# A change to a kernel

A Trainium2 kernel in Tile. Each change is traced through the code before it is run; then its result is given, and at the end why.

## The inputs

The reference program's inputs, by name, type and shape:

~~~text
L0_attn_hidden_states: float32 [8, 256, 256]
L0_attn_Wq: float32 [2048, 256]
L0_attn_Wk: float32 [2048, 256]
L0_attn_Wv: float32 [2048, 256]
L0_attn_Wg: float32 [2048, 256]
L0_attn_Wo: float32 [256, 2048]
L0_attn_Ws1: float32 [16, 256]
L0_attn_Ws2: float32 [1024, 16]
L0_attn_bs2: float32 [1024]
L0_attn_g_norm_weight: float32 [128]
L0_ffn_gate_W_packed: int32 [2048, 128]
L0_ffn_gate_scales: float32 [2048, 8]
L0_ffn_up_W_packed: int32 [2048, 128]
L0_ffn_up_scales: float32 [2048, 8]
L0_ffn_down_W_packed: int32 [256, 1024]
L0_ffn_down_scales: float32 [256, 64]
~~~

## The kernel

This version passes the check below.

~~~python
from contextlib import ExitStack
import numpy as np
import concourse.bass as bass
import concourse.tile as tile
from concourse import mybir
from concourse._compat import with_exitstack
from concourse.masks import make_identity, make_upper_triangular
F32 = mybir.dt.float32
I32 = mybir.dt.int32
AF = mybir.ActivationFunctionType
ALU = mybir.AluOpType
AX = mybir.AxisListType
PSUM = bass.MemoryType.PSUM
P = 128
B, T, D = 8, 256, 256
H, DK, M = 16, 128, 64
MLP = 2048
NTOK = B * T
G = 512
NG = NTOK // G
TC = G // P
EPS = 1e-5
CLAMP = 32.0
SCALE = DK ** -0.5
GELU_C = 0.7978845608028654
GELU_A = 0.044715
POS = {
    "scores": (0.0, 0.04),
    "turn": 0.07,
    "logits": 0.15,
    "softmax": 0.26,
    "weights": (0.19, 0.22),
    "low": 0.2,
    "states": 0.29,
    "outputs": (0.3, 0.36),
    "back": (0.6, 0.66),
    "close": (0.1, 0.25),
    "rope": (0.36, 0.45, 0.54, 0.63),
    "vg": (0.45, 0.55, 0.75, 0.88),
}
NORMS = {1: 1, 3: 2, 5: 3}
LAST = [1.8, 2.0]
DUE = [3, 6, 6, 7, 8, 9, 10, 11, 12, 12, 13, 14, 15, 16, 17, 18, 18, 19, 20, 21, 22, 23, 24]
@with_exitstack
def layer_kernel(ctx: ExitStack, tc: tile.TileContext, a: dict, out: bass.AP):
    nc = tc.nc
    const = ctx.enter_context(tc.tile_pool(name="const", bufs=1))
    ps_p = ctx.enter_context(tc.tile_pool(name="ps", bufs=8, space=PSUM))
    ln = ctx.enter_context(tc.tile_pool(name="ln", bufs=1))
    ff = ctx.enter_context(tc.tile_pool(name="ff", bufs=2))
    de = ctx.enter_context(tc.tile_pool(name="de", bufs=1))
    aw = ctx.enter_context(tc.tile_pool(name="aw", bufs=1))
    p1 = ctx.enter_context(tc.tile_pool(name="p1", bufs=1))
    p2 = ctx.enter_context(tc.tile_pool(name="p2", bufs=2))
    chains = []
    held = {}
    def need(*gens):
        while any(c in chains for c in gens):
            tick()
    def tick():
        for c in list(chains):
            if next(c, chains) is chains:
                chains.remove(c)
    def new(pool, shape, tag, bufs=1, dtype=F32):
        users = held.setdefault(tag, [])
        if len(users) >= bufs:
            need(*users[-bufs])
        t = pool.tile(shape, dtype, tag=tag, name=tag, bufs=bufs)
        users.append([])
        at_tag[id(t)] = t, users[-1]
        return t
    at_tag = {}
    def chain(gen, *tiles):
        chains.append(gen)
        for t in tiles:
            at_tag[id(t)][1].append(gen)
        return gen
    def bank():
        return new(ps_p, [P, 512], "ps", 8)
    res = const.tile([P, NTOK // P, D], F32, tag="res", name="res")
    xT = const.tile([P, 2, NTOK], F32, tag="xT", name="xT")
    ident = const.tile([P, P], F32, tag="ident", name="ident")
    mask = const.tile([P, 3 * P], F32, tag="mask", name="mask")
    tri, ones = mask[:, 0:P], mask[:, P : 2 * P]
    nhalf = const.tile([P, TC], F32, tag="nhalf", name="nhalf")
    cos = const.tile([P, T], F32, tag="cos", name="cos")
    sin = const.tile([P, T], F32, tag="sin", name="sin")
    w_s1 = const.tile([P, 2, 64], F32, tag="w_s1", name="w_s1")
    w_s2 = const.tile([64, H * M], F32, tag="w_s2", name="w_s2")
    one_at = const.tile([64, 1], F32, tag="one_at", name="one_at")
    gw = const.tile([P, 1], F32, tag="gw", name="gw")
    w_o = const.tile([P, H, D], F32, tag="w_o", name="w_o")
    w_gate = const.tile([P, 2, MLP], F32, tag="w_gate", name="w_gate")
    w_up = const.tile([P, 2, MLP], F32, tag="w_up", name="w_up")
    w_down = const.tile([P, 2, MLP], F32, tag="w_down", name="w_down")
    w_dn = w_down.rearrange("p n (c d) -> p (n c) d", d=D)
    steps = [(g, hp) for g in range(NG) for hp in range(H // 2)]
    N = len(steps)
    wts = {}
    def load_x(g):
        nc.sync.dma_start(
            out=res[:, g * TC : (g + 1) * TC, :],
            in_=a["x"][g * G : (g + 1) * G, :].rearrange("(i p) d -> p i d", p=P),
        )
    def load_w(n, k):
        if n < N:
            w = aw.tile([P, 2, 2, 2 * DK], F32, tag=f"wts{k}", name=f"wts{k}")
            nc.sync.dma_start(out=w, in_=a["wqkvg"][steps[n][1]][:, k : k + 2])
            wts[n, k] = w
    load_x(0)
    nc.sync.dma_start(out=w_s1.rearrange("p c f -> p (c f)"), in_=a["ws1"])
    nc.sync.dma_start(out=one_at, in_=a["one_at"])
    for r in (0, 32):
        nc.sync.dma_start(out=w_s2[r : r + 16, :], in_=a["ws2"])
        nc.sync.dma_start(out=w_s2[r + 16 : r + 17, :], in_=a["bs2"])
    load_w(0, 0)
    nc.sync.dma_start(out=cos, in_=a["cos"])
    nc.sync.dma_start(out=sin, in_=a["sin"])
    load_w(0, 2)
    make_identity(nc, ident)
    nc.gpsimd.memset(ones, 1.0)
    make_upper_triangular(nc, mask[:, 0:P])
    make_upper_triangular(nc, mask[:, 2 * P : 3 * P])
    nc.gpsimd.memset(nhalf, -0.5)
    ctx.enter_context(tc.manual_schedule())
    normed = {}
    def norm(g):
        st = ln.tile([P, TC, 6], F32, tag="st", name="st")
        mv = ln.tile([P, TC, 2], F32, tag="mv", name="mv")
        rstd = ln.tile([P, TC], F32, tag="rstd", name="rstd")
        for i in range(TC):
            nc.vector.bn_stats(st[:, i, :], res[:, g * TC + i, :])
            nc.vector.bn_aggr(mv[:, i, :], st[:, i, :])
        nc.vector.tensor_scalar(rstd, mv[:, :, 1], EPS, None, ALU.add)
        nc.gpsimd.tensor_tensor(rstd, rstd, nhalf, ALU.pow)
        yield
        for h in (0, 2):
            xn = ln.tile([P, 2, D], F32, tag="xn", name="xn")
            for i in range(2):
                nc.vector.tensor_scalar(
                    xn[:, i, :], res[:, g * TC + h + i, :], mv[:, h + i, 0:1],
                    rstd[:, h + i : h + i + 1], ALU.subtract, ALU.mult,
                )
            yield
            ps = bank()
            for c in range(2):
                for i in range(2):
                    nc.tensor.transpose(
                        ps[:, (2 * c + i) * P : (2 * c + i + 1) * P], xn[:, i, c::2], ident
                    )
            t = g * G + h * P
            nc.scalar.copy(xT[:, :, t : t + 2 * P], ps.rearrange("p (c t) -> p c t", c=2))
            yield
    LD, CH = 512, 256
    packed = {}
    parts = []
    def load_packed(m):
        if m < 12:
            pk = new(de, [P, LD], "pk", 2, I32)
            sc = new(de, [P, LD], "sc", 2)
            nc.sync.dma_start(out=pk, in_=a["codes"][m])
            nc.sync.dma_start(out=sc, in_=a["scales"][m])
            packed[m] = pk, sc
    def decode_next():
        m, o = len(parts) // 2, len(parts) % 2 * CH
        if o == 0:
            load_packed(m + 1)
        q, w = m // 3, (w_gate, w_up, w_down)[m % 3]
        pks, scs = packed[m]
        pk, sc = pks[:, o : o + CH], scs[:, o : o + CH]
        f = q * LD + o if m % 3 == 2 else o // CH * (MLP // 2) + q * CH
        w = w[:, :, f : f + CH]
        u = new(de, [P, 2, CH], "u", 2, I32)
        def work():
            for k, left in enumerate((28, 24)):
                nc.vector.tensor_scalar(
                    u[:, k, :], pk, left, 6, ALU.logical_shift_left, ALU.arith_shift_right
                )
            yield
            nc.vector.tensor_scalar(u, u, 0x81C00000 - (1 << 32), None, ALU.bitwise_and)
            nc.vector.scalar_tensor_tensor(
                w, u.bitcast(F32), 2.0 ** 126, sc.unsqueeze(1).to_broadcast([P, 2, CH]),
                ALU.mult, ALU.mult,
            )
        parts.append(chain(work(), pks, scs, u))
    inter = {}
    done = {}
    left = 4 + H // 2 // 2
    def added(t):
        done[t] = done.get(t, 0) + 1
        if done[t] == left:
            nc.sync.dma_start(
                out=out[t * P : (t + 2) * P, :].rearrange("(i p) d -> p i d", p=P),
                in_=res[:, t : t + 2, :],
            )
    def add_to(t, ps):
        r = res[:, t : t + 2, :]
        nc.vector.tensor_tensor(r, ps, r, ALU.add)
        added(t)
        yield
    def blocks(q):
        return (2 * q, 2 * q + 1, 2 * q + 8, 2 * q + 9)
    def ffn_block(g, n):
        gs = slice(g * G, (g + 1) * G)
        ns = slice(n * P, (n + 1) * P)
        if g == 0 and n < 8 and n % 2 == 0:
            while len(parts) < 6 * (n // 2 + 1):
                decode_next()
                tick()
            need(*parts)
        pg = pgt = bank()
        for c in range(2):
            nc.tensor.matmul(
                pg, lhsT=w_gate[:, c, ns], rhs=xT[:, c, gs], start=c == 0, stop=c == 1
            )
        t = new(ff, [P, G], "t", 2)
        def gated():
            nc.scalar.activation(t, pg, AF.Square)
            yield
            nc.gpsimd.tensor_scalar(t, t, GELU_A, 1.0, ALU.mult, ALU.add)
            yield
            nc.vector.tensor_tensor(t, pg, t, ALU.mult)
            yield
            nc.scalar.activation(t, t, AF.Tanh, scale=GELU_C)
            yield
            nc.vector.scalar_tensor_tensor(t, t, 1.0, pg, ALU.add, ALU.mult)
        first = chain(gated(), pgt, t)
        yield
        pu = bank()
        for c in range(2):
            nc.tensor.matmul(
                pu, lhsT=w_up[:, c, ns], rhs=xT[:, c, gs], start=c == 0, stop=c == 1
            )
        it = new(ff, [P, G], "inter", 5)
        def both():
            while first in chains:
                yield
            nc.vector.scalar_tensor_tensor(it, t, 0.5, pu, ALU.mult, ALU.mult)
            yield
        inter[g, n] = it, chain(both(), t, it, pu)
    def ffn_down(g, q, i):
        need(*(inter[g, n][1] for n in blocks(q)))
        pst = bank()
        ps = pst.rearrange("p (i d) -> p i d", i=2)
        for k in range(2):
            for n in blocks(q):
                nc.tensor.matmul(
                    ps[:, k, :], lhsT=inter[g, n][0][:, (i + k) * P : (i + k + 1) * P],
                    rhs=w_dn[:, n, :], start=n == 2 * q, stop=n == 2 * q + 9,
                )
        chain(add_to(g * TC + i, ps), pst)
    def ffn():
        for q in range(4):
            for g in range(NG):
                for _ in normed.pop(g, ()):
                    pass
                for n in blocks(q):
                    yield from ffn_block(g, n)
                    yield
                for i in (0, 2):
                    ffn_down(g, q, i)
                    yield
    cos_b = cos.unsqueeze(1).to_broadcast([P, 2, T])
    sin_b = sin.unsqueeze(1).to_broadcast([P, 2, T])
    of = {n: {} for n in range(N)}
    rTs = {}
    def load_wo():
        nc.sync.dma_start(out=gw, in_=a["gw"])
        for h in range(0, H, 4):
            nc.sync.dma_start(out=w_o[:, h : h + 4, :], in_=a["wo"][:, h : h + 4, :])
    def scale_wo(h):
        nc.gpsimd.tensor_scalar(
            w_o[:, h : h + 4, :], w_o[:, h : h + 4, :], gw, 0.5, ALU.mult, ALU.mult
        )
    def low_rank(g):
        rT = p1.tile([64, G], F32, tag="rT", name="rT")
        ps = bank()
        for c in range(2):
            nc.tensor.matmul(
                ps[0:64, :], lhsT=w_s1[:, c, :], rhs=xT[:, c, g * G : (g + 1) * G],
                start=c == 0, stop=c == 1,
            )
        nc.scalar.activation(rT, ps[0:64, :], AF.Identity, bias=one_at)
        rTs[g] = rT
    def states(n):
        g, hp = steps[n]
        ms = slice(hp * P, (hp + 1) * P)
        rT, to = rTs[g], of[n]
        es = to["es"] = new(p1, [P, TC, P], "es")
        esT = to["esT"] = new(p2, [P, G], "esT", 2)
        ps, psT = bank(), bank()
        for i in range(TC):
            ts = slice(i * P, (i + 1) * P)
            nc.tensor.matmul(ps[:, ts], lhsT=rT[0:17, ts], rhs=w_s2[0:17, ms], start=True, stop=True)
            nc.tensor.matmul(
                psT[:, ts], lhsT=w_s2[32:49, ms], rhs=rT[32:49, ts], start=True, stop=True
            )
        enz = to["enz"] = new(p2, [P, G], "enz", 2)
        def work():
            both = ((esT, psT), (es.rearrange("p i m -> p (i m)"), ps))
            for t, q in both:
                nc.vector.tensor_scalar(t, q, CLAMP, -CLAMP, ALU.min, ALU.max)
            yield
            for t, q in both:
                nc.scalar.activation(t, t, AF.Exp)
            yield
            for b in range(2):
                e = esT[:, b * T : (b + 1) * T]
                nc.vector.tensor_tensor_scan(
                    enz[:, b * T : (b + 1) * T], e, e, 0.0, ALU.add, ALU.max
                )
            yield
            for i in range(TC):
                r = enz[:, i * P : (i + 1) * P]
                nc.vector.reciprocal(r, r)
                yield
        to["states"] = chain(work(), ps, psT, es, esT, enz)
    def rope(n, j, which):
        g, hp = steps[n]
        w = wts[n, 0][:, which, :, j * DK : (j + 1) * DK]
        ps = bank()
        for c in range(2):
            nc.tensor.matmul(
                ps, lhsT=w[:, c, :], rhs=xT[:, c, g * G : (g + 1) * G], start=c == 0, stop=c == 1
            )
        tag = "qk"[which]
        y = new(p2, [P, 2, T], tag, 2)
        z = new(p2, [P, 2, T], "z", 2)
        pv = ps.rearrange("p (b t) -> p b t", b=2)
        def work():
            nc.scalar.copy(z[0:64], pv[64:128])
            nc.scalar.copy(z[64:128], pv[0:64])
            nc.vector.tensor_tensor(y, pv, cos_b, ALU.mult)
            yield
            nc.gpsimd.tensor_tensor(z, z, sin_b, ALU.mult)
            nc.gpsimd.tensor_tensor(y, y, z, ALU.add)
        of[n][tag, j] = y, chain(work(), ps, y, z)
    def value(n, i):
        to = of[n]
        if i == 0:
            to["v"] = new(p2, [P, TC, 2 * DK], "v")
        v, (pst, ps) = to["v"], vg(n, 0, i)
        def work():
            nc.scalar.copy(v[:, i : i + 2, :], ps)
            yield
        to["v", i] = chain(work(), pst, v)
    def gate(n, i):
        to = of[n]
        if i == 0:
            to["sg"] = new(p2, [P, TC, 2 * DK], "sgate")
        s, (pst, ps) = to["sg"][:, i : i + 2, :], vg(n, 1, i)
        def work():
            nc.scalar.activation(s, ps, AF.Tanh, scale=0.5)
            yield
            nc.vector.scalar_tensor_tensor(s, s, 1.0, ps, ALU.add, ALU.mult)
        to["sg", i] = chain(work(), pst, to["sg"])
    def vg(n, which, i):
        g, w = steps[n][0], wts[n, 2]
        pst = bank()
        ps = pst.rearrange("p (i d) -> p i d", i=2)
        for k in range(2):
            tt = slice(g * G + (i + k) * P, g * G + (i + k + 1) * P)
            for c in range(2):
                nc.tensor.matmul(
                    ps[:, k, :], lhsT=xT[:, c, tt], rhs=w[:, which, c, :],
                    start=c == 0, stop=c == 1,
                )
        return pst, ps
    def masked(ts, pss):
        for t, ps in zip(ts, pss):
            nc.vector.tensor_tensor(t, ps[:, 0 : 3 * P], mask, ALU.mult)
        yield
    def scores(n, j):
        (q, qc), (k, kc) = of[n]["q", j], of[n]["k", j]
        need(qc, kc)
        pss, ats = [], []
        for b in range(2):
            ps = bank()
            nc.tensor.matmul(
                ps[:, 0:T], lhsT=k[:, b, 0:P], rhs=q[:, b, :], start=True, stop=True
            )
            nc.tensor.matmul(
                ps[:, T : T + P], lhsT=k[:, b, P:T], rhs=q[:, b, P:T], start=True, stop=True
            )
            pss.append(ps)
            ats.append(new(p2, [P, 3 * P], "at", 5))
        of[n]["at", j] = ats, chain(masked(ats, pss), *ats, *pss)
    def logits(n):
        to = of[n]
        need(to["at", 0][1], to["at", 1][1], to["states"])
        es, enz = to["es"], to["enz"]
        ps = bank()
        for b in range(2):
            for c, q0 in ((0, 0), (1, P)):
                for j in range(2):
                    nc.tensor.matmul(
                        ps[j * M : (j + 1) * M, b * T + q0 : (b + 1) * T],
                        lhsT=es[:, 2 * b + c, j * M : (j + 1) * M],
                        rhs=to["at", j][0][b][:, 2 * c * P : 2 * c * P + T - q0],
                        start=c == 0, stop=c == 1,
                    )
        ok = to["ok"] = new(p1, [P, G], "ok")
        def work():
            nc.vector.tensor_tensor(ok, ps, enz, ALU.mult)
            yield
        to["logits"] = chain(work(), ps, ok, enz)
    def softmax(n):
        to = of[n]
        need(to["logits"])
        ps = bank()
        for i in range(TC):
            ts = slice(i * P, (i + 1) * P)
            nc.tensor.transpose(ps[:, ts], to["ok"][:, ts], ident)
        pr = to["pr"] = new(p1, [P, TC * 2, M], "pr")
        mx = new(p2, [P, TC * 2], "mx", 2)
        sm = new(p2, [P, TC * 2], "smx", 2)
        eps = to["eps"] = new(p2, [P, TC * 2], "eps", 2)
        pv = ps.rearrange("p (k m) -> p k m", m=M)
        def work():
            nc.vector.tensor_reduce(mx, pv, AX.X, ALU.max)
            nc.vector.tensor_scalar(mx, mx, -SCALE, None, ALU.mult)
            yield
            for k in range(TC * 2):
                nc.scalar.activation(
                    pr[:, k, :], pv[:, k, :], AF.Exp, bias=mx[:, k : k + 1], scale=SCALE,
                    accum_out=sm[:, k : k + 1],
                )
            yield
            nc.vector.scalar_tensor_tensor(eps, sm, EPS, sm, ALU.mult, ALU.mult)
        to["softmax"] = chain(work(), ps, pr, mx, sm, eps)
    def turn(n):
        to = of[n]
        need(to["softmax"])
        prf, enz = to["pr"].rearrange("p k m -> p (k m)"), to["enz"]
        ps = bank()
        for i in range(TC):
            nc.tensor.transpose(ps[:, i * P : (i + 1) * P], prf[:, i * P : (i + 1) * P], ident)
        prT = to["prT"] = new(p1, [P, G], "prT")
        def work():
            nc.vector.tensor_tensor(prT, ps, enz, ALU.mult)
            yield
        to["turn"] = chain(work(), ps, prT, to["pr"], enz)
    def weights(n, b):
        to = of[n]
        need(to["turn"])
        prT, esT = to["prT"], to["esT"]
        pss, wt = [bank(), bank()], []
        t0 = b * T
        for j in range(2):
            wt.append(new(p2, [P, 3 * P], "at", 5))
        for j in range(2):
            mj = slice(j * M, (j + 1) * M)
            nc.tensor.matmul(
                pss[j][:, 0:T], lhsT=esT[mj, t0 : t0 + P], rhs=prT[mj, t0 : t0 + T],
                start=True, stop=True,
            )
            nc.tensor.matmul(
                pss[j][:, T : T + P], lhsT=esT[mj, t0 + P : t0 + T], rhs=prT[mj, t0 + P : t0 + T],
                start=True, stop=True,
            )
        to["wt", b] = wt, chain(masked(wt, pss), *wt, *pss)
    def outputs(n, j):
        to = of[n]
        need(to["wt", 0][1], to["wt", 1][1], *(to[k, i] for k in ("v", "sg") for i in (0, 2)))
        v, sg, eps = to["v"], to["sg"], to["eps"]
        pot = bank()
        po = pot.rearrange("p (i d) -> p i d", d=DK)
        for b in range(2):
            w = to["wt", b][0][j]
            v0 = v[:, 2 * b, j * DK : (j + 1) * DK]
            v1 = v[:, 2 * b + 1, j * DK : (j + 1) * DK]
            nc.tensor.matmul(po[:, 2 * b, :], lhsT=w[:, 0:P], rhs=v0, start=True, stop=True)
            nc.tensor.matmul(
                po[:, 2 * b + 1, :], lhsT=w[:, P : 2 * P], rhs=v0, start=True, stop=False
            )
            nc.tensor.matmul(
                po[:, 2 * b + 1, :], lhsT=w[:, 2 * P : 3 * P], rhs=v1, start=False, stop=True
            )
        ss = new(p2, [P, TC], "ss", 2)
        og = new(p2, [P, TC, DK], "og", 2)
        def work():
            for i in range(TC):
                nc.scalar.activation(
                    og[:, i, :], po[:, i, :], AF.Square, accum_out=ss[:, i : i + 1]
                )
            yield
            nc.vector.scalar_tensor_tensor(ss, ss, 1.0 / DK, eps[:, j::2], ALU.mult, ALU.add)
            nc.gpsimd.tensor_tensor(ss, ss, nhalf, ALU.pow)
            yield
            yield
            for i in range(TC):
                nc.vector.scalar_tensor_tensor(
                    og[:, i, :], po[:, i, :], ss[:, i : i + 1],
                    sg[:, i, j * DK : (j + 1) * DK], ALU.mult, ALU.mult,
                )
        to["og", j] = og, chain(work(), pot, ss, og, eps, sg)
    def turn_back(n, j):
        og, c = of[n]["og", j]
        need(c)
        ps = bank()
        for i in range(TC):
            nc.tensor.transpose(ps[:, i * P : (i + 1) * P], og[:, i, :], ident)
        ogT = new(p2, [P, G], "ogT", 4)
        def work():
            nc.scalar.copy(ogT, ps)
            yield
        of[n]["ogT", j] = ogT, chain(work(), ps, ogT)
    def close(n, i):
        g, hp = steps[n]
        ogT = [of[m]["ogT", j] for m in (n - 1, n) for j in range(2)]
        need(*(c for _, c in ogT))
        pst = bank()
        ps = pst.rearrange("p (i d) -> p i d", i=2)
        for k in range(2):
            for hh in range(4):
                nc.tensor.matmul(
                    ps[:, k, :], lhsT=ogT[hh][0][:, (i + k) * P : (i + k + 1) * P],
                    rhs=w_o[:, (hp // 2) * 4 + hh, :], start=hh == 0, stop=hh == 3,
                )
        chain(add_to(g * TC + i, ps), pst)
    FIRST = 2
    banks = NG * (MLP // P * 2 + 8)
    weight = [0.0] * FIRST + [1.0] * (N - 1 - FIRST) + LAST
    feeding = ffn()
    due = DUE
    def norm_part(it):
        next(it, None)
    for _ in norm(0):
        pass
    load_packed(0)
    low_rank(0)
    states(0)
    tick()
    for j in range(2):
        for which in range(2):
            rope(0, j, which)
            tick()
    load_w(1, 0)
    fed = 0
    norms = {}
    sent = 0
    for n in range(N + 1):
        at = []
        def put(place, f, *args):
            at.append((place, len(at), f, args))
        if n < N:
            g, hp = steps[n]
            if n + 1 < N:
                if hp == 7:
                    put(POS["low"], low_rank, g + 1)
                put(POS["states"], states, n + 1)
                for k, (j, which) in enumerate(((0, 0), (0, 1), (1, 0), (1, 1))):
                    put(POS["rope"][k], rope, n + 1, j, which)
                put(POS["rope"][3], load_w, n + 2, 0)
            for k, (f, i) in enumerate(((value, 0), (value, 2), (gate, 0), (gate, 2))):
                put(POS["vg"][k], f, n, i)
            put(POS["vg"][3], load_w, n + 1, 2)
            for j in range(2):
                put(POS["scores"][j], scores, n, j)
            put(POS["logits"], logits, n)
            put(POS["softmax"], softmax, n)
            if n == 1:
                put(0.5, load_wo)
            if n == 2:
                for h in range(0, H, 4):
                    put(0.3 + 0.04 * h, scale_wo, h)
            gn = NORMS.get(n)
            if gn:
                put(0.0, load_x, gn)
                it = norm(gn)
                normed[gn] = it
                for k in range(5):
                    put(0.3 + 0.12 * k, norm_part, it)
        if n:
            put(POS["turn"], turn, n - 1)
            for k in range(2):
                put(POS["weights"][k], weights, n - 1, k)
                put(POS["outputs"][k], outputs, n - 1, k)
                put(POS["back"][k], turn_back, n - 1, k)
            if n % 2 == 1 and n > 1:
                for k in range(2):
                    put(POS["close"][k], close, n - 2, 2 * k)
            if n == N:
                for k in range(2):
                    put(2.0, close, N - 1, 2 * k)
        upto = round(banks * sum(weight[: n + 1]) / sum(weight))
        for k in range(upto - fed):
            put((k + 0.5) / (upto - fed), lambda: next(feeding, None))
        fed = upto
        upto = due[n] if n < len(due) else 24
        for k in range(sent, upto):
            put((k - sent + 0.3) / (upto - sent), lambda k=k: k < len(parts) or decode_next())
        sent = max(sent, upto)
        for _, _, f, args in sorted(at, key=lambda e: e[:2]):
            f(*args)
            tick()
    while chains:
        tick()
def _tables():
    pos = np.arange(T, dtype=np.float32)
    inv = np.float32(1.0) / np.float32(10000.0) ** (
        np.arange(0, DK, 2, dtype=np.float32) / np.float32(DK)
    )
    ang = (pos[None, :] * inv[:, None].astype(np.float32)).astype(np.float32)
    c, s = np.cos(ang).astype(np.float32), np.sin(ang).astype(np.float32)
    return np.concatenate([c, c]), np.concatenate([-s, s])
def _layout(x):
    c = np.ascontiguousarray
    half = MLP // 2
    def pairs(ws):
        w = np.stack([w.T.reshape(P, 2, H // 2, 2 * DK) for w in ws])
        return c(w.transpose(3, 1, 0, 2, 4))
    def packed_in(w):
        return c(w.reshape(half, 2, -1).transpose(2, 1, 0).reshape(-1, MLP))
    def quarters(spread, of):
        ws = [packed_in(n[ff + w + of]).reshape(-1, 2, 4, 256) for w in ("gate", "up")]
        ws = [w.transpose(2, 0, 1, 3).reshape(4, -1, 512) for w in ws]
        w = n[ff + "down" + of]
        w = w.T.reshape(8, -1, D).transpose(1, 0, 2).reshape(-1, 4, 512)
        ws.append(w.transpose(1, 0, 2))
        return c(np.stack([[spread(w[q]) for w in ws] for q in range(4)]).reshape(12, P, 512))
    cos, sin = _tables()
    n = {k: np.asarray(v) for k, v in x.items()}
    at, ff = "L0_attn_", "L0_ffn_"
    return {
        "x": c(n[at + "hidden_states"].reshape(NTOK, D)),
        "wqkvg": pairs([n[at + w] for w in ("Wq", "Wk", "Wv", "Wg")]),
        "wo": c(n[at + "Wo"].T.reshape(H, DK, D).transpose(1, 0, 2)),
        "ws1": c(np.pad(n[at + "Ws1"].T.reshape(P, 2, 1, 16), [(0, 0)] * 3 + [(0, 16)]).repeat(2, 2).reshape(P, 128)),
        "one_at": (np.arange(64) % 32 == 16).astype(np.float32).reshape(64, 1),
        "ws2": c(n[at + "Ws2"].T),
        "bs2": c(n[at + "bs2"].reshape(1, H * M)),
        "gw": c(n[at + "g_norm_weight"].reshape(DK, 1)),
        "codes": quarters(lambda w: w, "_W_packed"),
        "scales": quarters(lambda w: w.repeat(16, 0), "_scales"),
        "cos": c(cos),
        "sin": c(sin),
    }
def kernel(**inputs):
    import concourse.bacc as bacc
    from concourse.bass_utils import run_bass_kernel_spmd
    nc = bacc.Bacc("TRN2", target_bir_lowering=False, num_devices=1)
    arrays, aps = {}, {}
    for name, v in _layout(inputs).items():
        key = f"in_{name}_dram"
        arrays[key] = v
        aps[name] = nc.dram_tensor(key, v.shape, mybir.dt.from_np(v.dtype), kind="ExternalInput").ap()
    out = nc.dram_tensor("out_0_dram", (NTOK, D), F32, kind="ExternalOutput").ap()
    with tile.TileContext(nc) as tc:
        layer_kernel(tc, aps, out)
    r = run_bass_kernel_spmd(nc, [arrays], core_ids=[0])
    return r.results[0]["out_0_dram"].reshape(B, T, D)
~~~

## The check

Each version is built for the chip and then run in the instruction-level simulator with its race detector on. The run must end, and the outputs must be finite and agree with the reference within bounds. A version can fail by a data race, a semaphore race, a deadlock, NaN or inf, wrong values, a read of memory that it has not written, or a refusal by the build. The simulator fills memory that was never written with NaN and refuses most reads of bytes that still belong to an earlier tile. Tile gives a tile its slot at its first write; tiles of one tag take their slots in the order in which the code first writes them, while other ready work may be reordered; a deadlock over slots is found when the kernel is built.

## Change 1, to the kernel above

~~~diff
--- before.py
+++ after.py
@@ -26,21 +26,29 @@
 GELU_A = 0.044715
 POS = {
     "scores": (0.0, 0.04),
-    "turn": 0.07,
-    "logits": 0.15,
-    "softmax": 0.26,
+    "turn": (0.07,),
+    "logits": (0.15,),
+    "softmax": (0.26,),
     "weights": (0.19, 0.22),
-    "low": 0.2,
-    "states": 0.29,
+    "low": (0.2,),
+    "states": (0.29,),
     "outputs": (0.3, 0.36),
     "back": (0.6, 0.66),
     "close": (0.1, 0.25),
     "rope": (0.36, 0.45, 0.54, 0.63),
     "vg": (0.45, 0.55, 0.75, 0.88),
 }
-NORMS = {1: 1, 3: 2, 5: 3}
+START = {
+    -1: {"states": (0.45,), "rope": (0.3, 0.4, 0.5, 0.6)},
+    0: {"vg": (0.0, 0.03, 0.06, 0.1), "scores": (0.13, 0.2), "states": (0.16,), "logits": (0.35,),
+        "softmax": (0.5,), "rope": (0.25, 0.4, 0.55, 0.7)},
+}
+FEED = {-1: (0.6, 1.0)}
+NORMS = {0: 1, 2: 2, 5: 3}
+NORM_AT = (0.3, 0.32, 0.45, 0.5, 0.6, 0.65)
+FIRST = [0.4, 1.0]
 LAST = [1.8, 2.0]
-DUE = [3, 6, 6, 7, 8, 9, 10, 11, 12, 12, 13, 14, 15, 16, 17, 18, 18, 19, 20, 21, 22, 23, 24]
+DUE = [4, 6, 6, 7, 8, 9, 10, 10, 11, 12, 12, 13, 14, 15, 16, 16, 17, 18, 18, 19, 20, 21, 22, 23, 24]
 @with_exitstack
 def layer_kernel(ctx: ExitStack, tc: tile.TileContext, a: dict, out: bass.AP):
     nc = tc.nc
@@ -97,17 +105,18 @@
     steps = [(g, hp) for g in range(NG) for hp in range(H // 2)]
     N = len(steps)
     wts = {}
-    def load_x(g):
+    def load_x(t, k):
         nc.sync.dma_start(
-            out=res[:, g * TC : (g + 1) * TC, :],
-            in_=a["x"][g * G : (g + 1) * G, :].rearrange("(i p) d -> p i d", p=P),
+            out=res[:, t : t + k, :],
+            in_=a["x"][t * P : (t + k) * P, :].rearrange("(i p) d -> p i d", p=P),
         )
     def load_w(n, k):
         if n < N:
             w = aw.tile([P, 2, 2, 2 * DK], F32, tag=f"wts{k}", name=f"wts{k}")
             nc.sync.dma_start(out=w, in_=a["wqkvg"][steps[n][1]][:, k : k + 2])
             wts[n, k] = w
-    load_x(0)
+    load_x(0, 2)
+    load_x(2, 2)
     nc.sync.dma_start(out=w_s1.rearrange("p c f -> p (c f)"), in_=a["ws1"])
     nc.sync.dma_start(out=one_at, in_=a["one_at"])
     for r in (0, 32):
@@ -116,7 +125,6 @@
     load_w(0, 0)
     nc.sync.dma_start(out=cos, in_=a["cos"])
     nc.sync.dma_start(out=sin, in_=a["sin"])
-    load_w(0, 2)
     make_identity(nc, ident)
     nc.gpsimd.memset(ones, 1.0)
     make_upper_triangular(nc, mask[:, 0:P])
@@ -124,48 +132,53 @@
     nc.gpsimd.memset(nhalf, -0.5)
     ctx.enter_context(tc.manual_schedule())
     normed = {}
-    def norm(g):
-        st = ln.tile([P, TC, 6], F32, tag="st", name="st")
-        mv = ln.tile([P, TC, 2], F32, tag="mv", name="mv")
-        rstd = ln.tile([P, TC], F32, tag="rstd", name="rstd")
-        for i in range(TC):
-            nc.vector.bn_stats(st[:, i, :], res[:, g * TC + i, :])
+    def norm(g, h):
+        st = new(ln, [P, 2, 6], "st", 2)
+        mv = new(ln, [P, 2, 2], "mv", 2)
+        rstd = new(ln, [P, 2], "rstd", 2)
+        xn = new(ln, [P, 2, D], "xn", 2)
+        for i in range(2):
+            nc.vector.bn_stats(st[:, i, :], res[:, g * TC + h + i, :])
             nc.vector.bn_aggr(mv[:, i, :], st[:, i, :])
         nc.vector.tensor_scalar(rstd, mv[:, :, 1], EPS, None, ALU.add)
-        nc.gpsimd.tensor_tensor(rstd, rstd, nhalf, ALU.pow)
+        nc.gpsimd.tensor_tensor(rstd, rstd, nhalf[:, 0:2], ALU.pow)
         yield
-        for h in (0, 2):
-            xn = ln.tile([P, 2, D], F32, tag="xn", name="xn")
+        for i in range(2):
+            nc.vector.tensor_scalar(
+                xn[:, i, :], res[:, g * TC + h + i, :], mv[:, i, 0:1],
+                rstd[:, i : i + 1], ALU.subtract, ALU.mult,
+            )
+        yield
+        ps = bank()
+        for c in range(2):
             for i in range(2):
-                nc.vector.tensor_scalar(
-                    xn[:, i, :], res[:, g * TC + h + i, :], mv[:, h + i, 0:1],
-                    rstd[:, h + i : h + i + 1], ALU.subtract, ALU.mult,
-                )
-            yield
-            ps = bank()
-            for c in range(2):
-                for i in range(2):
-                    nc.tensor.transpose(
-                        ps[:, (2 * c + i) * P : (2 * c + i + 1) * P], xn[:, i, c::2], ident
-                    )
-            t = g * G + h * P
+                nc.tensor.transpose(
+                    ps[:, (2 * c + i) * P : (2 * c + i + 1) * P], xn[:, i, c::2], ident
+                )
+        t = g * G + h * P
+        def work():
             nc.scalar.copy(xT[:, :, t : t + 2 * P], ps.rearrange("p (c t) -> p c t", c=2))
             yield
+        normed.setdefault(g, []).append(chain(work(), ps, xn))
+        yield
     LD, CH = 512, 256
     packed = {}
     parts = []
     def load_packed(m):
         if m < 12:
-            pk = new(de, [P, LD], "pk", 2, I32)
-            sc = new(de, [P, LD], "sc", 2)
+            pk = new(de, [P, LD], "pk", 3, I32)
+            sc = new(de, [P, LD], "sc", 3)
             nc.sync.dma_start(out=pk, in_=a["codes"][m])
             nc.sync.dma_start(out=sc, in_=a["scales"][m])
             packed[m] = pk, sc
     def decode_next():
-        m, o = len(parts) // 2, len(parts) % 2 * CH
-        if o == 0:
+        q, k = divmod(len(parts), 6)
+        m, o = 3 * q + (0, 1, 0, 1, 2, 2)[k], (0, 0, CH, CH, 0, CH)[k]
+        if k == 1 and q:
             load_packed(m + 1)
-        q, w = m // 3, (w_gate, w_up, w_down)[m % 3]
+        if k >= 4:
+            load_packed(3 * q + k - 1)
+        w = (w_gate, w_up, w_down)[m % 3]
         pks, scs = packed[m]
         pk, sc = pks[:, o : o + CH], scs[:, o : o + CH]
         f = q * LD + o if m % 3 == 2 else o // CH * (MLP // 2) + q * CH
@@ -198,16 +211,17 @@
         nc.vector.tensor_tensor(r, ps, r, ALU.add)
         added(t)
         yield
+    def decoded(k):
+        while len(parts) < k:
+            decode_next()
+            tick()
+        need(*parts[:k])
     def blocks(q):
         return (2 * q, 2 * q + 1, 2 * q + 8, 2 * q + 9)
     def ffn_block(g, n):
         gs = slice(g * G, (g + 1) * G)
         ns = slice(n * P, (n + 1) * P)
-        if g == 0 and n < 8 and n % 2 == 0:
-            while len(parts) < 6 * (n // 2 + 1):
-                decode_next()
-                tick()
-            need(*parts)
+        decoded(6 * (n % 8 // 2) + 2 * (n // 8) + 2)
         pg = pgt = bank()
         for c in range(2):
             nc.tensor.matmul(
@@ -239,6 +253,7 @@
             yield
         inter[g, n] = it, chain(both(), t, it, pu)
     def ffn_down(g, q, i):
+        decoded(6 * q + 6)
         need(*(inter[g, n][1] for n in blocks(q)))
         pst = bank()
         ps = pst.rearrange("p (i d) -> p i d", i=2)
@@ -252,8 +267,7 @@
     def ffn():
         for q in range(4):
             for g in range(NG):
-                for _ in normed.pop(g, ()):
-                    pass
+                need(*normed[g])
                 for n in blocks(q):
                     yield from ffn_block(g, n)
                     yield
@@ -273,6 +287,7 @@
             w_o[:, h : h + 4, :], w_o[:, h : h + 4, :], gw, 0.5, ALU.mult, ALU.mult
         )
     def low_rank(g):
+        need(*normed[g])
         rT = p1.tile([64, G], F32, tag="rT", name="rT")
         ps = bank()
         for c in range(2):
@@ -280,12 +295,15 @@
                 ps[0:64, :], lhsT=w_s1[:, c, :], rhs=xT[:, c, g * G : (g + 1) * G],
                 start=c == 0, stop=c == 1,
             )
-        nc.scalar.activation(rT, ps[0:64, :], AF.Identity, bias=one_at)
-        rTs[g] = rT
+        def work():
+            nc.scalar.activation(rT, ps[0:64, :], AF.Identity, bias=one_at)
+            yield
+        rTs[g] = rT, chain(work(), ps)
     def states(n):
         g, hp = steps[n]
         ms = slice(hp * P, (hp + 1) * P)
-        rT, to = rTs[g], of[n]
+        (rT, c), to = rTs[g], of[n]
+        need(c)
         es = to["es"] = new(p1, [P, TC, P], "es")
         esT = to["esT"] = new(p2, [P, G], "esT", 2)
         ps, psT = bank(), bank()
@@ -518,78 +536,73 @@
                     rhs=w_o[:, (hp // 2) * 4 + hh, :], start=hh == 0, stop=hh == 3,
                 )
         chain(add_to(g * TC + i, ps), pst)
-    FIRST = 2
     banks = NG * (MLP // P * 2 + 8)
-    weight = [0.0] * FIRST + [1.0] * (N - 1 - FIRST) + LAST
+    weight = FIRST + [1.0] * (N + 2 - len(FIRST) - len(LAST)) + LAST
     feeding = ffn()
-    due = DUE
-    def norm_part(it):
-        next(it, None)
-    for _ in norm(0):
-        pass
-    load_packed(0)
-    low_rank(0)
-    states(0)
-    tick()
-    for j in range(2):
-        for which in range(2):
-            rope(0, j, which)
-            tick()
-    load_w(1, 0)
-    fed = 0
-    norms = {}
-    sent = 0
-    for n in range(N + 1):
+    for m in range(2):
+        load_packed(m)
+    load_w(0, 2)
+    load_packed(2)
+    fed = sent = 0
+    for n in range(-1, N + 1):
         at = []
-        def put(place, f, *args):
+        pos = START.get(n, {})
+        def put(name, k, f, *args):
+            place = pos.get(name, POS[name])
+            at.append((place[k], len(at), f, args))
+        def put_at(place, f, *args):
             at.append((place, len(at), f, args))
-        if n < N:
-            g, hp = steps[n]
-            if n + 1 < N:
-                if hp == 7:
-                    put(POS["low"], low_rank, g + 1)
-                put(POS["states"], states, n + 1)
-                for k, (j, which) in enumerate(((0, 0), (0, 1), (1, 0), (1, 1))):
-                    put(POS["rope"][k], rope, n + 1, j, which)
-                put(POS["rope"][3], load_w, n + 2, 0)
+        def put_norm(g, places):
+            halves = [norm(g, h) for h in (0, 2)]
+            for k, place in enumerate(places):
+                put_at(place, next, halves[k % 2])
+        if n == -1:
+            put_norm(0, [0.0] * 4 + [0.1] * 2)
+            put_at(0.2, low_rank, 0)
+        if n + 1 < N:
+            if n >= 0 and steps[n][1] == 7:
+                put("low", 0, low_rank, steps[n][0] + 1)
+            put("states", 0, states, n + 1)
+            for k, (j, which) in enumerate(((0, 0), (0, 1), (1, 0), (1, 1))):
+                put("rope", k, rope, n + 1, j, which)
+            put("rope", 3, load_w, n + 2, 0)
+        if 0 <= n < N:
             for k, (f, i) in enumerate(((value, 0), (value, 2), (gate, 0), (gate, 2))):
-                put(POS["vg"][k], f, n, i)
-            put(POS["vg"][3], load_w, n + 1, 2)
+                put("vg", k, f, n, i)
+            put("vg", 3, load_w, n + 1, 2)
             for j in range(2):
-                put(POS["scores"][j], scores, n, j)
-            put(POS["logits"], logits, n)
-            put(POS["softmax"], softmax, n)
-            if n == 1:
-                put(0.5, load_wo)
-            if n == 2:
-                for h in range(0, H, 4):
-                    put(0.3 + 0.04 * h, scale_wo, h)
-            gn = NORMS.get(n)
-            if gn:
-                put(0.0, load_x, gn)
-                it = norm(gn)
-                normed[gn] = it
-                for k in range(5):
-                    put(0.3 + 0.12 * k, norm_part, it)
-        if n:
-            put(POS["turn"], turn, n - 1)
+                put("scores", j, scores, n, j)
+            put("logits", 0, logits, n)
+            put("softmax", 0, softmax, n)
+        if n == 1:
+            put_at(0.5, load_wo)
+        if n == 2:
+            for h in range(0, H, 4):
+                put_at(0.3 + 0.04 * h, scale_wo, h)
+        gn = NORMS.get(n)
+        if gn:
+            put_at(0.0, load_x, gn * TC, TC)
+            put_norm(gn, NORM_AT)
+        if n > 0:
+            put("turn", 0, turn, n - 1)
             for k in range(2):
-                put(POS["weights"][k], weights, n - 1, k)
-                put(POS["outputs"][k], outputs, n - 1, k)
-                put(POS["back"][k], turn_back, n - 1, k)
+                put("weights", k, weights, n - 1, k)
+                put("outputs", k, outputs, n - 1, k)
+                put("back", k, turn_back, n - 1, k)
             if n % 2 == 1 and n > 1:
                 for k in range(2):
-                    put(POS["close"][k], close, n - 2, 2 * k)
+                    put("close", k, close, n - 2, 2 * k)
             if n == N:
                 for k in range(2):
-                    put(2.0, close, N - 1, 2 * k)
-        upto = round(banks * sum(weight[: n + 1]) / sum(weight))
+                    put_at(2.0, close, N - 1, 2 * k)
+        upto = round(banks * sum(weight[: n + 2]) / sum(weight))
+        lo, hi = FEED.get(n, (0.0, 1.0))
         for k in range(upto - fed):
-            put((k + 0.5) / (upto - fed), lambda: next(feeding, None))
+            put_at(lo + (hi - lo) * (k + 0.5) / (upto - fed), next, feeding, None)
         fed = upto
-        upto = due[n] if n < len(due) else 24
+        upto = DUE[n + 1] if n + 1 < len(DUE) else 24
         for k in range(sent, upto):
-            put((k - sent + 0.3) / (upto - sent), lambda k=k: k < len(parts) or decode_next())
+            put_at((k - sent + 0.3) / (upto - sent), lambda k=k: k < len(parts) or decode_next())
         sent = max(sent, upto)
         for _, _, f, args in sorted(at, key=lambda e: e[:2]):
             f(*args)
~~~

### Trace

1. Hunks in order.
- `POS` scalars become tuples. `START` and `FEED` give steps -1 and 0 other places, `NORMS` becomes {0:1, 2:2, 5:3}, and `FIRST` and `DUE` change.
- `load_x(t, k)` loads k token tiles, and `load_w(0, 2)` moves later.
- `norm(g, h)` works on one half, with tags st, mv, rstd and xn at 2 buffers. Its copy into xT becomes a chain kept in `normed[g]`.
- pk and sc go from 2 to 3 buffers, and the decode order changes.
- `decoded(k)` replaces the quarter gate in `ffn_block` and is added to `ffn_down`.
- `low_rank` puts its activation in a chain, and `states` needs that chain.
- The main loop starts at n = -1 and takes over the former preamble.

2. Names and loads. `load_x(0, 2)` and `load_x(2, 2)` fill res tiles 0..3. `load_x(gn * TC, TC)` at n=0 fills tiles 4..7 at place 0.0, and `NORM_AT` starts at 0.3. `wts[0, 2]` is written before the loop and first read by `value(0, 0)` in step 0. Nothing is read under a missing name.

3. Norm. Six puts alternate `halves[k % 2]`, so each half gets three `next` calls, and the generator has three yields. No StopIteration arises. xn is written in stage two and read by the transposes in stage three. `nhalf[:, 0:2]` matches rstd [P, 2]. GPSIMD has only SBUF operands there, and the Trainium skill's PSUM page forbids it PSUM only. This closes.

4. Is `normed[g]` there when asked for?
- `low_rank(0)` sits at 0.2 and the last norm stage at 0.1. `low_rank(1)` comes at n=7, after norm 1 at n=0. Groups 2 and 3 are asked for at n=15 and n=23, after norms at n=2 and n=5.
- The ffn takes 10 `next` calls per group and quarter, 160 in all. The weights sum to 0.4 + 1 + 30 + 3.8 = 35.2.
- Calls done after n = -1, 0, 1, 2, 3, 4, 5, 6 are 2, 6, 11, 15, 20, 25, 29, 34. Call 11 (group 1) falls in n=1, call 21 in n=4 and call 31 in n=6. Each norm is one step or more earlier.

5. Decode. Quarter 0 takes (m, o) = (0,0), (1,0), (0,256), (1,256), (2,0), (2,256).
- Loads 0, 1, 2 come first. k=4 loads 3 and needs m=0's chains (parts 0 and 2); k=5 loads 4 and needs parts 1 and 3. In quarter 1, k=1 loads 5 into m=2's slot after parts 4 and 5.
- The last quarter asks for 12 and 13, which `if m < 12` drops.
- `ffn_block` for n=0 asks for 2 parts (gate and up, columns 0..255). n=8 asks for 4 (columns 1024..1279). `ffn_down` asks for 6. For q=3 and n=14 the count is 18+2+2=22, right for parts 18..21. The coverage is exact.

6. Space, since pk and sc grow by 4096 bytes and xn by 2048.
- const: six tensors of 16384 = 98304, plus 512+1536+1024+1024+512+4096 = 8704, gives 107008.
- aw 8192, de 12288+4096, ff 4096+10240, xn 4096, p1 five of 2048 = 10240.
- p2: esT, enz, q, k, z, v, sgate and og at 4096 each = 32768, plus at 7680 and ogT 8192 = 48640.
- The total is 208896. The small tiles at 32-byte steps add about 608, giving 209504. The Trainium skill's SBUF page gives about 208 KiB usable, 212992 bytes. It fits.

7. Single-buffer tags under the new places. At n=-1 the order is low_rank 0.2, rope 0.3 and 0.4, states(0) 0.45, rope 0.5 and 0.6, then `load_w(1, 0)` after the last rope. wts0 is reloaded only after its four readers are written. At n=0 `load_w(1, 2)` follows `gate(0, 2)` at 0.1. The q and k slots that `rope(1, 0)` takes at 0.25 and 0.4 were read by `scores(0, 0)` at 0.13; `rope(1, 1)` comes at 0.55 and 0.7, after `scores(0, 1)` at 0.2. These hold.

8. es at n=0: is it still read when states(1) rewrites it?
- `es = to["es"] = new(p1, [P, TC, P], "es")` has one buffer. Its only registered chain is the states chain, so `need(*users[-bufs])` waits only for `states(0)`'s chain, not for the reader.
- The reader is `lhsT=es[:, 2 * b + c, j * M : (j + 1) * M]` in `logits`.
- Before the change logits stood at 0.15 and states at 0.29, so logits(n) was written before es(n+1).
- `START[0]` has `"states": (0.16,)` and `"logits": (0.35,)`. The order is scores(0,0) 0.13, states(1) 0.16, scores(0,1) 0.2, rope(1) 0.25, logits(0) 0.35.
- The `tick()` after states(1) runs `nc.vector.tensor_scalar(t, q, CLAMP, -CLAMP, ALU.min, ALU.max)` for esT and then es. The second is the first write of es(1), and it needs the slot of es(0).

9. Following that wait. Tile releases es(0) after all its accessors, and the logits(0) matmuls are among them. Those matmuls read `to["at", 1]`, which `masked` writes on VectorE for scores(0,1), emitted after the es(1) clamp.
- With `tc.manual_schedule()` entered, VectorE is taken to keep the written order. The clamp of es(1) then waits for logits(0); logits(0) waits for the mask multiply of scores(0,1); that multiply stands behind the clamp on the same engine. The Trainium skill's tensor-engine page calls the VectorE queue strict FIFO. The cycle is closed.
- It is no silent overwrite, because the slot is withheld until its release.

10. Would reordering open it? If the scheduler let the later multiply pass the clamp, logits(0) could run: its at, enz and bank do not depend on es(1), and ps of states(1) holds one of eight banks. What `manual_schedule` permits is not printed. The interleaving by `chains` and `tick` shows the written order is meant to be the engine order.

11. Other steps. For n >= 1 logits is at 0.15 and states at 0.29, in the safe order. n=-1 has no earlier es. esT and enz have two buffers, so states(1) takes free ones. rT is rewritten at n=7, 0.2, after states(7) was written at n=6. Only step 0 has the cycle.

12. Weighing. Decode, norm, space and feed counts close. The one fault is es with a single slot, asked for at 0.16 before its reader at 0.35, with a VectorE producer of that reader between them. Under written order this is certain on every run and should be found at the build as a slot deadlock. The remaining doubt is whether the scheduler may lift the mask multiply ahead. The forecast is a deadlock.

Verdict before the run: it deadlocks (chance of passing: 20 in 100).

### Result

The version deadlocked.

~~~text
DeadlockException: Deadlock detected!
Tile wts0_495 (needed by I-496, InstDMACopy from kernel.py::116) is waiting for a slot of tag 'wts0' (without tag= or offset=, a tile's tag is its name) of pool 'aw' (bufs=1); all of that tag's slots are held by wts0_250.
Tile es_331 (needed by I-348, InstTensorScalarPtr from kernel.py::320) is waiting for a slot of tag 'es' (without tag= or offset=, a tile's tag is its name) of pool 'p1' (bufs=1); all of that tag's slots are held by es_205.
If the tiles on a line above must be live at the same time, raise bufs= for their tag or give some of them another tag.
  line 662, in kernel: with tile.TileContext(nc) as tc:
~~~

## Trying a fix

Steps 8 and 9 found this: es_331 is the es of states(1), es_205 that of states(0), still owed to logits(0). The wts0 line follows: load_w(2, 0) waits for rope(1) matmuls queued behind logits(0). Placing states after logits costs no space, unlike a second es slot.

~~~diff
--- before.py
+++ after.py
@@ -41,5 +41,5 @@
 START = {
     -1: {"states": (0.45,), "rope": (0.3, 0.4, 0.5, 0.6)},
-    0: {"vg": (0.0, 0.03, 0.06, 0.1), "scores": (0.13, 0.2), "states": (0.16,), "logits": (0.35,),
+    0: {"vg": (0.0, 0.03, 0.06, 0.1), "scores": (0.13, 0.2), "states": (0.36,), "logits": (0.35,),
         "softmax": (0.5,), "rope": (0.25, 0.4, 0.55, 0.7)},
 }
~~~

With states(1) at 0.36, the matmuls of logits(0) and the mask multiplies they need are written before the first write of es(1), as in every later step. logits(1) still finds its states chain a step later. No tile or byte is added. The new decode order has not yet been proved by a run, so a hidden second fault is the remaining risk. Chance of passing: 88 in 100.

The patched version passed the check.

The run confirms that with `"states": (0.36,)` the build finds no deadlock and the check passes; the patched version was not run on a chip. The patch cures the fault. It gives up the early place of `states(1)`, which now follows `logits(0)` instead of standing before `scores(0, 1)`. A second buffer for es would be another place to mend; by the trace's total it adds 2048 bytes and fits, but no run tested it.

## Why change 1 failed

The deciding rule is Tile's: a tile takes its slot at its first write, and a slot is freed only after the last use of the tile that holds it. Before the change, `POS` put logits at 0.15 and states at 0.29 in every step, so the reader of the old es was written before the next first write. `need` gave no protection in step 0: when `states(1)` asked for es, `logits(0)` had not been written, and its chain is registered on `ps, ok, enz`, not on es.

On a chip. The build stops while the instructions are being ordered, so no program exists and nothing reaches a chip.

The trace in hindsight. The forecast was right. Steps 8 and 9 decided it and hold. Recounted: weights 35.2, 160 calls, 209504 bytes. Steps 9 and 10 left open what `manual_schedule` permits, which is not printed; the failing run is consistent with the multiply not being lifted past the clamp. The trace did not foresee the wts0 line; step 7 followed wts0 only through n=-1, where its account holds. The patched version passed, so the check found no second fault behind the first.

To carry over. When a change moves emission places in a manually scheduled kernel, check for each tag, whatever its number of slots, that the last reader of the tile whose slot is reused is written before the first write of the tile that takes the slot. If it is not, check whether that reader needs, directly or through other engines, work that is queued behind that write.
